# A change to a kernel

A Trainium2 kernel in raw Bass. Each change is traced through the code before it is run; then its result is given, and at the end why.

## The inputs

From the reference program:

~~~python
kernel_name = 'mk_cond_resid_d1_seqx_r2_babfcd'
_drawn_inputs = setup_inputs
def setup_inputs(seed: int=0):
    np.random.seed(seed)
    _w = jnp.asarray
    def _rec_inputs():
        import jax
        import jax.numpy as jnp
        _rk = jax.random.key(seed)
        x = 4.136e-05 + 0.9999 * jax.random.normal(jax.random.fold_in(_rk, 1), (128, 128, 512), jnp.float32)
        _lenS = 128 - jax.random.randint(jax.random.fold_in(_rk, 7), (128,), 0, max(1, 128 // 4) + 1, jnp.int32)
        _lenS2 = 128 - jax.random.randint(jax.random.fold_in(_rk, 8), (128,), 0, max(1, 128 // 4) + 1, jnp.int32)
        cond_1024 = -0.00499425 + 1.0058 * jax.random.normal(jax.random.fold_in(_rk, 11), (128, 512), jnp.float32)
        return (x, cond_1024)
    x, cond_1024 = _rec_inputs()
    def _L0_cond_setup():
        import jax, jax.numpy as jnp
        import numpy as np
        B, N, D, C = (32, 128, 512, 512)
        key = jax.random.key(seed)
        k1, k2, k3, k4 = jax.random.split(key, 4)
        scale = 1.0 / np.sqrt(D)
        return {'encoded_utterance': jax.random.normal(k1, (B, D), dtype=jnp.float32), 'element_embeddings': jax.random.normal(k2, (B, N, D), dtype=jnp.float32), 'weight_matrix': jax.random.normal(k3, (2 * D, C), dtype=jnp.float32) * scale, 'W_proj': jax.random.normal(k4, (D, D), dtype=jnp.float32) * scale, 'b_proj': jnp.zeros((D,), dtype=jnp.float32)}
    _L0_cond_all = _L0_cond_setup()
    _L0_cond_in = {k: v for k, v in _L0_cond_all.items() if k in ('weight_matrix', 'W_proj', 'b_proj')}
    del _L0_cond_all
    return {'x': x, 'cond_1024': cond_1024, 'L0_cond_weight_matrix': _L0_cond_in['weight_matrix'], 'L0_cond_W_proj': _L0_cond_in['W_proj'], 'L0_cond_b_proj': _L0_cond_in['b_proj']}
def setup_inputs(seed=0):
    import zlib
    import numpy as np
    out = dict(_drawn_inputs(seed))
    spreads = {'L0_cond_b_proj': (0.0, 0.1)}
    factors = {}
    for name, (base, spread) in spreads.items():
        noise = np.random.default_rng([zlib.crc32(name.encode()), seed]).standard_normal(out[name].shape)
        drawn = base * np.exp(spread * noise) if base else spread * noise
        out[name] = jnp.asarray(drawn.astype(out[name].dtype))
    for name, factor in factors.items():
        out[name] = (out[name] * factor).astype(out[name].dtype)
    return out
~~~

## The kernel

This version passes the check below. Parts that the changes do not touch are left out, as marked.

~~~python
from contextlib import ExitStack
import concourse.bass as bass
from concourse import mybir
F32 = mybir.dt.float32
F32R = mybir.dt.float32r
BF16 = mybir.dt.bfloat16
ALU = mybir.AluOpType
ACT = mybir.ActivationFunctionType
P = 128
# ... lines 10 to 18 stand in the diff
def build_cond_residual(nc, x, cond, weight_matrix, w_proj, b_proj, out):
    B, N, D = x.shape
    C = weight_matrix.shape[1]
    assert B == P and D == C == 4 * P
    NJ = D // P
    NM = B // Q
    T = TILES_PER_CHUNK
    H = C // 2
    TILE = NM * P
# ... lines 28 to 34 stand in the diff
    b_proj_dram = b_proj.rearrange("(p j) -> p j", j=NJ)
    x_dram = x.rearrange("(i m) n (q w) -> q i m n w", m=NM, q=NQ)
    with ExitStack() as ctx:
        def sb(name, shape, dt=F32):
            return ctx.enter_context(nc.sbuf_tensor(name, shape, dt))
        def sem(name):
            return ctx.enter_context(nc.semaphore(name))
        head_raw = sb("head_raw", [P, HEAD * TILE])
        quad_raw = [sb(f"quad_raw{s}", [P, QUAD * TILE]) for s in range(2)]
        work = [sb(f"work{s}", [P, 6 * S]) for s in range(2)]
        hi = [sb(f"hi{s}", [P, 7 * S], F32R) for s in range(2)]
        lo = [sb(f"lo{s}", [P, 7 * S], F32R) for s in range(2)]
        y = [sb(f"y{s}", [P, QUAD, C]) for s in range(2)]
        snap_rows = [sb(f"snap_rows{s}", [P, T * H]) for s in range(4)]
        snap2 = [rows[:, :].rearrange("p (t c) -> p t c", t=T) for rows in snap_rows[0:2]]
        snap5 = [rows[:, :].rearrange("p (t c) -> p t c", t=T) for rows in snap_rows[2:4]]
        w_e = sb("w_e", [P, NJ, C])
        w_hi = sb("w_hi", [P, NJ, C], F32R)
        w_lo = sb("w_lo", [P, NJ, C], F32R)
        t_hi = sb("t_hi", [P, 4, T, H], F32R)
        t_lo = sb("t_lo", [P, 4, T, H], F32R)
        w_proj_sb = sb("w_proj_sb", [P, NJ, C])
        w_u = sb("w_u", [P, NJ, C])
        b_proj_sb = sb("b_proj_sb", [P, NJ])
        cond_sb = sb("cond_sb", [B, D])
# ... lines 60 to 78 stand in the diff
        bias_psum = banks[3][:, 0, :]
        UP, A22, S1, S2, S3, S4 = 0, 2, 3, 4, 5, 6
        W_A22, W_S3, W_S2, W_S4 = 2, 3, 4, 5
        def slot(buf, at, count=1):
            return buf[:, at * S:(at + count) * S].rearrange("p (r b) -> p r b", b=P)
        a_up = [slot(work[s], 0, 2) for s in range(2)]
        a11 = [slot(work[s], 0) for s in range(2)]
        a12 = [slot(work[s], 1) for s in range(2)]
        a22 = [slot(work[s], W_A22) for s in range(2)]
        s3 = [slot(work[s], W_S3) for s in range(2)]
        s2 = [slot(work[s], W_S2) for s in range(2)]
# ... lines 90 to 112 stand in the diff
        ident_zeroed = sem("ident_zeroed")
        ident_ready = sem("ident_ready")
        cond_flipped = sem("cond_flipped")
        cond_ready = sem("cond_ready")
# ... lines 117 to 121 left out
        bias_copied = sem("bias_copied")
        bias_ready = sem("bias_ready")
        w_diag_ready = sem("w_diag_ready")
        w_hi_ready = [sem(f"w_hi_ready{j}") for j in range(NJ)]
        w_lo_ready = [sem(f"w_lo_ready{j}") for j in range(NJ)]
# ... lines 127 to 136 stand in the diff
        a21_turned = sem("a21_turned")
        a22_turned = sem("a22_turned")
        s1_ready = sem("s1_ready")
        s2_ready = sem("s2_ready")
        s3_ready = sem("s3_ready")
        s4_ready = sem("s4_ready")
        up_hi = sem("up_hi")
        a22_hi = sem("a22_hi")
        s1_hi = sem("s1_hi")
        s2_hi = sem("s2_hi")
# ... lines 147 to 151 left out
        s2_lo = sem("s2_lo")
# ... lines 153 to 162 left out
        b_seeded = sem("b_seeded")
        c_seeded = sem("c_seeded")
        snap2_taken = sem("snap2_taken")
        snap5_taken = sem("snap5_taken")
        c11_out = sem("c11_out")
        c12_out = sem("c12_out")
        c21_out = sem("c21_out")
        c22_out = sem("c22_out")
        b_end_seeded = sem("b_end_seeded")
        m2_end_done = sem("m2_end_done")
        c11_end_out = sem("c11_end_out")
        stored = [sem(f"stored{s}") for s in range(2)]
        last_stored = sem("last_stored")
        block = ctx.enter_context(nc.Block())
# ... lines 177 to 192 stand in the diff
                                 x_dram[q, :, :, bass.ds(HEAD + k * QUAD, QUAD), :]).then_inc(quad_loaded[p], 16)
            def load_direct(c):
                sp.dma_start(direct[:, c * T:(c + 1) * T, :],
                             x[:, c * T:(c + 1) * T, :]).then_inc(direct_loaded[c], 16)
            def load_w_e(n):
                sp.dma_start(w_e[:, 2 * n:2 * n + 2, :], w_e_dram[:, 2 * n:2 * n + 2, :]).then_inc(w_e_loaded[n], 16)
            sp.dma_start(cond_sb[:, :], cond).then_inc(cond_loaded, 16)
            for n in range(2):
                sp.dma_start(w_proj_sb[:, 2 * n:2 * n + 2, :],
                             w_proj_dram[:, 2 * n:2 * n + 2, :]).then_inc(w_proj_loaded[n], 16)
            load_direct(0)
            for n in range(2):
                load_w_e(n)
# ... lines 206 to 221 stand in the diff
                    load_quad(k + 2, p)
                if store:
                    sp.wait_ge(c12_out, k)
                    sp.wait_ge(c11_out, k)
                    sp.wait_ge(c21_out, k)
                    sp.dma_start(out[:, bass.ds(HEAD + (k - 1) * QUAD, QUAD), :],
                                 y[1 - p][:, :, :]).then_inc(stored[1 - p], 16)
            period(1, 1, True, True)
# ... lines 230 to 250 stand in the diff
            pool.memset(ident[:, :], 0.0).then_inc(ident_zeroed, 1)
# ... lines 252 to 282 stand in the diff
                pool.wait_ge(s3_hi, k + 1)
                pool.tensor_tensor(slot(lo[p], S3), s3[p], slot(hi[p], S3).bitcast(F32),
                                   ALU.subtract).then_inc(s3_lo, 1)
# ... lines 286 to 303 stand in the diff
            act.wait_ge(cond_flipped, 1)
            act.copy(cond_t[:, :, :], flip_psum).then_inc(cond_ready, 1)
            act.wait_ge(h_summed, 1)
            act.copy(h[:, :], h_psum).then_inc(h_ready, 1)
            for n in range(T):
                direct_hi(n)
# ... lines 310 to 340 stand in the diff
            def hi_s2(k, p, first):
                part(k, p, first, s2_ready, s2[p], S2, m6_done, s2_hi)
            def hi_a22(k, p, first):
                part(k, p, first, a22_turned, a22[p], A22, m4_done, a22_hi)
            def hi_s4(k, p, first):
                part(k, p, first, s4_ready, s4[p], S4, m3_done, s4_hi)
            def hi_s3(k, p, first):
# ... lines 348 to 361 stand in the diff
                act.copy(c_bank[p], bias_step[:, :].unsqueeze(1).to_broadcast([P, T, H])).then_inc(c_seeded, 1)
            def c21(k, p):
                act.wait_ge(m4_done, k + 1)
                act.copy(y[p][:, lower, left], a_bank[p]).then_inc(c21_out, 1)
# ... lines 366 to 372 stand in the diff
                early = first and p == 0
                if ahead:
                    seed_c(k + 1, 1 - p, early)
                    up(k + 1, 1 - p, early)
                act.wait_ge(m5_done, k + 1)
                if not first:
                    act.wait_ge(c22_out, k - 1)
                act.copy(snap5[p][:, :, :], c_bank[p]).then_inc(snap5_taken, 1)
                if not (first and p == 0):
                    c21(k - 1, 1 - p)
                if ahead:
                    seed_a(k + 1, 1 - p, early)
                    hi_s1(k + 1, 1 - p, early)
                act.wait_ge(m6_done, k + 1)
                if not first:
                    act.wait_ge(c12_out, k - 1)
                act.copy(snap2[p][:, :, :], a_bank[p]).then_inc(snap2_taken, 1)
                if ahead:
                    hi_s2(k + 1, 1 - p, early)
                    hi_a22(k + 1, 1 - p, early)
                    hi_s4(k + 1, 1 - p, early)
                    hi_s3(k + 1, 1 - p, early)
# ... lines 395 to 405 stand in the diff
            period(0, 0, True, True)
            period(1, 1, True, True)
# ... lines 408 to 488 stand in the diff
                dve.wait_ge(snap5_taken, k + 1)
                dve.tensor_tensor(y[p][:, lower, right], a_bank[p], snap5[p][:, :, :], ALU.add).then_inc(c22_out, 1)
            dve.memset(zeros[:, :], 0.0).then_inc(zeros_ready, 1)
            def add_identity(j):
                dve.wait_ge(w_e_loaded[j // 2], 16)
                diag = w_e[:, j, :].rearrange("p (a r) -> p a r", r=NJ)[:, :, j]
                dve.tensor_tensor(diag, diag, ident[:, :], ALU.add).then_inc(w_diag_ready, 1)
            def split_direct(n):
                dve.wait_ge(direct_hi_ready, n + 1)
                dve.tensor_tensor(x_lo[n // T][:, n % T, :, :], direct_psum[n % T],
                                  x_hi[n // T][:, n % T, :, :].bitcast(F32), ALU.subtract).then_inc(direct_lo_ready, 1)
            def split_w(j):
                dve.wait_ge(w_hi_ready[j], 1)
                dve.tensor_tensor(w_lo[:, j, :], w_e[:, j, :], w_hi[:, j, :].bitcast(F32),
                                  ALU.subtract).then_inc(w_lo_ready[j], 1)
            dve.wait_ge(ident_ready, 1)
            add_identity(0)
            dve.wait_ge(w_diag_ready, 1)
            dve.tensor_copy(w_hi[:, 0, :], w_e[:, 0, :]).then_inc(w_hi_ready[0], 1)
            split_direct(0)
            add_identity(1)
            split_direct(1)
            add_identity(2)
# ... lines 512 to 551 stand in the diff
                for _ in range(count):
                    pe.matmul(banks[3][:, 0, :], zeros[:, 0:P], zeros[:, :], start=True, stop=True)
            def flip(psum, cols, done):
                for j in range(NJ):
                    last = pe.transpose(psum[:, j, :], cols[:, j, :], ident[:, :])
                last.then_inc(done, 1)
            def by_j(rows):
# ... lines 559 to 566 left out
            for j in range(NJ):
                pe.wait_ge(w_proj_loaded[j // 2], 16)
                last = pe.matmul(h_psum, cond_t[:, j, :], w_proj_sb[:, j, :], start=(j == 0), stop=(j == NJ - 1))
            last.then_inc(h_summed, 1)
            for t in range(T):
                pe.wait_ge(direct_loaded[0], 16)
# ... lines 573 to 578 left out
            for j in range(NJ + 1):
                if j < NJ:
# ... lines 581 to 585 left out
                    for t in range(T):
                        if j == 0:
                            pe.wait_ge(direct_lo_ready, t + 1)
                        product(t, x_lo[0], w_hi, j)
                if j == NJ - 1:
                    for t in range(T):
                        pe.wait_ge(direct_loaded[1], 16)
                        flip(direct_psum[t], by_j(direct[:, T + t, :]), direct_flipped)
                if j > 0:
                    pe.wait_ge(w_lo_ready[j - 1], 1)
                    for t in range(T):
                        last = product(t, x_hi[0], w_lo, j - 1, last=(j == NJ))
            last.then_inc(multiplied, 1)
            def plain(c):
                for t in range(T):
                    for j in range(NJ):
                        pe.matmul(banks[c][:, t, :], x_hi[c][:, t, j, :], w_hi[:, j, :], start=(j == 0), stop=False)
                        pe.matmul(banks[c][:, t, :], x_hi[c][:, t, j, :], w_lo[:, j, :], start=False, stop=False)
# ... lines 604 to 623 stand in the diff
                    for j in range(T):
                        pe.matmul(psum[:, t, :], a_hi[:, 2 * j + t, :], b_hi[:, j, :], start=False, stop=False,
                                  skip_group_check=True)
                        pe.matmul(psum[:, t, :], a_hi[:, 2 * j + t, :], b_lo[:, j, :], start=False, stop=False,
                                  skip_group_check=True)
                        last = pe.matmul(psum[:, t, :], a_lo[:, 2 * j + t, :], b_hi[:, j, :], start=False,
                                         stop=(j == T - 1), skip_group_check=True)
                return last
            def b_of(w, e, cols):
                return w[:, 2 * e:2 * e + 2, cols]
            def m1(k, p):
                pe.wait_ge(up_lo, k + 1)
                pe.wait_ge(a_seeded, k + 1)
                three_passes(a_bank[p], slot(hi[p], UP), slot(lo[p], UP),
                             b_of(w_hi, 0, left), b_of(w_lo, 0, left)).then_inc(m1_done, 1)
            def m5(k, p):
                pe.wait_ge(s1_lo, k + 1)
                pe.wait_ge(c_seeded, k + 1)
                three_passes(c_bank[p], slot(hi[p], S1), slot(lo[p], S1), t_hi[:, 0], t_lo[:, 0]).then_inc(m5_done, 1)
            def m4(k, p):
                pe.wait_ge(a22_lo, k + 1)
                pe.wait_ge(c22_out, k + 1)
                three_passes(a_bank[p], slot(hi[p], A22), slot(lo[p], A22), t_hi[:, 3], t_lo[:, 3]).then_inc(m4_done, 1)
            def m6(k, p):
                pe.wait_ge(s2_lo, k + 1)
                pe.wait_ge(b_seeded, k + 1)
                three_passes(a_bank[p], slot(hi[p], S2), slot(lo[p], S2), t_hi[:, 1], t_lo[:, 1]).then_inc(m6_done, 1)
            def m2(k, p):
                three_passes(b_bank, slot(hi[p], UP + 1), slot(lo[p], UP + 1),
                             b_of(w_hi, 1, left), b_of(w_lo, 1, left)).then_inc(m2_done, 1)
            def m3(k, p):
                pe.wait_ge(s4_lo, k + 1)
                pe.wait_ge(snap5_taken, k + 1)
                three_passes(c_bank[p], slot(hi[p], S4), slot(lo[p], S4),
                             b_of(w_hi, 1, right), b_of(w_lo, 1, right)).then_inc(m3_done, 1)
            def m7(k, p):
                pe.wait_ge(s3_lo, k + 1)
                pe.wait_ge(snap2_taken, k + 1)
                three_passes(a_bank[p], slot(hi[p], S3), slot(lo[p], S3), t_hi[:, 2], t_lo[:, 2]).then_inc(m7_done, 1)
            def period(k, p, first):
                m1(k, p)
                if first:
                    pe.wait_ge(t_lo_ready, 1)
                m5(k, p)
                if not first:
                    m4(k - 1, 1 - p)
                if first:
                    pe.wait_ge(t_lo_ready, 2)
                m6(k, p)
                m2(k, p)
                m3(k, p)
                if first:
                    pe.wait_ge(t_lo_ready, 3)
                m7(k, p)
            period(0, 0, True)
            pe.wait_ge(t_lo_ready, 4)
            period(1, 1, False)
# ... lines 681 to 700 stand in the diff
    import numpy as np
    import concourse.bacc as bacc
    from concourse.bass_utils import run_bass_kernel_spmd
    nc = bacc.Bacc("TRN2", target_bir_lowering=False, num_devices=1)
# ... lines 705 to 713 left out
~~~

## The check

Each version is built for the chip and then run in the instruction-level simulator with its race detector on. The run must end, and the outputs must be finite and agree with the reference within bounds. A version can fail by a data race, a semaphore race, a deadlock, NaN or inf, wrong values, a read of memory that it has not written, or a refusal by the build. The simulator fills memory that was never written with NaN and refuses most reads of bytes that still belong to an earlier tile.

## Change 1, to the kernel above

~~~diff
--- before.py
+++ after.py
@@ -10,9 +10,8 @@
 Q = 32
 NQ = P // Q
 TILES_PER_CHUNK = 2
-HEAD_CHUNKS = 4
+HEAD_CHUNKS = 2
 QUAD = 4
-DIRECT = 2
 WARM_UP = 6
 WARM_ON = 3
 WARM_LATE = 2
@@ -28,7 +27,7 @@
     S = QUAD * P
     HEAD = HEAD_CHUNKS * T
     QUADS = (N - HEAD) // QUAD
-    assert T == 2 and HEAD == 2 * QUAD and HEAD + QUADS * QUAD == N and QUADS % 2 == 0
+    assert T == 2 and HEAD == QUAD and HEAD + QUADS * QUAD == N and QUADS % 2 == 1
     w_u_dram = weight_matrix[0:D, :].rearrange("(p j) c -> p j c", j=NJ)
     w_e_dram = weight_matrix[D:2 * D, :].rearrange("(p j) c -> p j c", j=NJ)
     w_proj_dram = w_proj.rearrange("(p j) c -> p j c", j=NJ)
@@ -60,19 +59,18 @@
         cond_t = sb("cond_t", [P, NJ, B])
         u_t = sb("u_t", [P, NJ, B])
         bias = sb("bias", [P, C])
+        t_sum = sb("t_sum", [P, 4, T, H])
         bias_step = sb("bias_step", [P, H])
         ident = sb("ident", [P, P])
         zeros = sb("zeros", [P, C], BF16)
         scratch = sb("scratch", [P, 1])
         banks = [ctx.enter_context(nc.psum_tensor(f"banks{s}", [P, T, C], F32)) for s in range(4)]
         def of_chunk(bufs, c):
-            return bufs[c // 2][:, c % 2 * T * S:(c % 2 + 1) * T * S].rearrange("p (t j b) -> p t j b", t=T, j=NJ)
-        x_t = [of_chunk(work, c) for c in range(HEAD_CHUNKS)]
+            return bufs[1][:, c * T * S:(c + 1) * T * S].rearrange("p (t j b) -> p t j b", t=T, j=NJ)
         x_hi = [of_chunk(hi, c) for c in range(HEAD_CHUNKS)]
         x_lo = [of_chunk(lo, c) for c in range(HEAD_CHUNKS)]
-        t_sum = [work[n // 2][:, (4 + n % 2) * S:(5 + n % 2) * S].rearrange("p (j c) -> p j c", j=T) for n in range(4)]
         h = snap_rows[0]
-        direct = head_raw[:, 0:DIRECT * T * TILE].rearrange("p (n d) -> p n d", n=DIRECT * T)
+        direct = head_raw[:, :].rearrange("p (n d) -> p n d", n=HEAD)
         direct_psum = [banks[2][:, t, :].rearrange("p (j b) -> p j b", j=NJ) for t in range(T)]
         flip_psum = banks[3][:, 1, :].rearrange("p (j b) -> p j b", j=NJ)
         h_psum = banks[3][:, 0, :]
@@ -90,23 +88,23 @@
         s4 = [slot(work[s], W_S4) for s in range(2)]
         def bank(n):
             return banks[n // 2][:, n % 2, :]
-        a21 = bank(0).rearrange("p (r b) -> p r b", b=P)
-        s1 = bank(1).rearrange("p (r b) -> p r b", b=P)
-        a_bank = [bank(2).rearrange("p (t c) -> p t c", t=T), bank(6).rearrange("p (t c) -> p t c", t=T)]
-        c_bank = [bank(3).rearrange("p (t c) -> p t c", t=T), bank(5).rearrange("p (t c) -> p t c", t=T)]
-        b_bank = bank(4).rearrange("p (t c) -> p t c", t=T)
-        b_bank_end = bank(7).rearrange("p (t c) -> p t c", t=T)
+        a21 = bank(4).rearrange("p (r b) -> p r b", b=P)
+        s1 = bank(5).rearrange("p (r b) -> p r b", b=P)
+        a_bank = [bank(6).rearrange("p (t c) -> p t c", t=T), bank(2).rearrange("p (t c) -> p t c", t=T)]
+        c_bank = [bank(1).rearrange("p (t c) -> p t c", t=T), bank(3).rearrange("p (t c) -> p t c", t=T)]
+        b_bank = bank(0).rearrange("p (t c) -> p t c", t=T)
+        b_bank_end = c_bank[1]
         left, right = slice(0, H), slice(H, C)
         upper, lower = slice(0, T), slice(T, 2 * T)
         cond_loaded = sem("cond_loaded")
         w_proj_loaded = [sem(f"w_proj_loaded{n}") for n in range(2)]
         b_proj_loaded = sem("b_proj_loaded")
         w_e_loaded = [sem(f"w_e_loaded{n}") for n in range(2)]
-        direct_loaded = [sem(f"direct_loaded{c}") for c in range(DIRECT)]
+        direct_loaded = [sem(f"direct_loaded{c}") for c in range(HEAD_CHUNKS)]
         direct_flipped = sem("direct_flipped")
         direct_hi_ready = sem("direct_hi_ready")
         w_u_loaded = sem("w_u_loaded")
-        head_loaded = [sem(f"head_loaded{n}") for n in range(HEAD_CHUNKS)]
+        first_loaded = [sem(f"first_loaded{n}") for n in range(2)]
         quad_loaded = [sem(f"quad_loaded{s}") for s in range(2)]
         zeros_ready = sem("zeros_ready")
         scratch_written = sem("scratch_written")
@@ -127,10 +125,7 @@
         t_summed = sem("t_summed")
         t_hi_ready = sem("t_hi_ready")
         t_lo_ready = sem("t_lo_ready")
-        turned = sem("turned")
-        head_hi_ready = sem("head_hi_ready")
         direct_lo_ready = sem("direct_lo_ready")
-        head_lo_ready = sem("head_lo_ready")
         multiplied = sem("multiplied")
         evacuated = sem("evacuated")
         up_turned = sem("up_turned")
@@ -177,16 +172,16 @@
         LOADS = NQ * 16
         def raw_rows(buf, count):
             return buf[:, 0:count * TILE].rearrange("p (m n w) -> p m n w", m=NM, n=count)
-        def head_chunk(c):
-            return head_raw[:, c * T * TILE:(c + 1) * T * TILE].rearrange("p (m n w) -> p m n w", m=NM, n=T)
+        def first_half(n):
+            return quad_raw[0][:, n * T * TILE:(n + 1) * T * TILE].rearrange("p (m n w) -> p m n w", m=NM, n=T)
         def stores_before(k, p):
-            return (k - p) * 8 + 16
+            return (k + p) * 8
         @block.sync
         def _(sp):
-            def load_head(c):
+            def load_first(n):
                 for q in range(NQ):
-                    sp.dma_start(head_chunk(c)[Q * q:Q * (q + 1)],
-                                 x_dram[q, :, :, c * T:(c + 1) * T, :]).then_inc(head_loaded[c], 16)
+                    sp.dma_start(first_half(n)[Q * q:Q * (q + 1)],
+                                 x_dram[q, :, :, HEAD + n * T:HEAD + (n + 1) * T, :]).then_inc(first_loaded[n], 16)
             def load_quad(k, p):
                 for q in range(NQ):
                     sp.dma_start(raw_rows(quad_raw[p], QUAD)[Q * q:Q * (q + 1)],
@@ -206,16 +201,13 @@
             load_direct(1)
             sp.dma_start(b_proj_sb[:, :], b_proj_dram).then_inc(b_proj_loaded, 16)
             sp.dma_start(w_u[:, :, :], w_u_dram).then_inc(w_u_loaded, 16)
-            load_head(2)
-            load_head(3)
-            load_quad(0, 0)
+            load_first(0)
+            load_first(1)
             load_quad(1, 1)
-            sp.wait_ge(evacuated, 2)
-            sp.dma_start(out[:, 0:QUAD, :], y[0][:, :, :]).then_inc(stored[0], 16)
             sp.wait_ge(a22_turned, 1)
             load_quad(2, 0)
             sp.wait_ge(evacuated, HEAD_CHUNKS)
-            sp.dma_start(out[:, QUAD:2 * QUAD, :], y[1][:, :, :]).then_inc(stored[1], 16)
+            sp.dma_start(out[:, 0:HEAD, :], y[1][:, :, :]).then_inc(stored[1], 16)
             def period(k, p, load, store):
                 if load:
                     sp.wait_ge(a22_turned, k + 1)
@@ -230,21 +222,22 @@
             with sp.Fori(1, QUADS // 2 - 1) as it:
                 for p in range(2):
                     period(it * 2 + p, p, True, True)
-            period(QUADS - 2, 0, False, True)
-            period(QUADS - 1, 1, False, True)
+            period(QUADS - 3, 0, True, True)
+            period(QUADS - 2, 1, False, True)
+            period(QUADS - 1, 0, False, True)
             n = N - QUAD
             sp.wait_ge(c11_out, QUADS)
-            sp.dma_start(out[:, n, left], y[1][:, 0, left]).then_inc(last_stored, 16)
+            sp.dma_start(out[:, n, left], y[0][:, 0, left]).then_inc(last_stored, 16)
             sp.wait_ge(c22_out, QUADS)
-            sp.dma_start(out[:, n + T:n + QUAD, right], y[1][:, lower, right]).then_inc(last_stored, 16)
+            sp.dma_start(out[:, n + T:n + QUAD, right], y[0][:, lower, right]).then_inc(last_stored, 16)
             sp.wait_ge(c12_out, QUADS)
-            sp.dma_start(out[:, n:n + T, right], y[1][:, upper, right]).then_inc(last_stored, 16)
+            sp.dma_start(out[:, n:n + T, right], y[0][:, upper, right]).then_inc(last_stored, 16)
             sp.wait_ge(c21_out, QUADS)
-            sp.dma_start(out[:, n + T:n + QUAD, left], y[1][:, lower, left]).then_inc(last_stored, 16)
+            sp.dma_start(out[:, n + T:n + QUAD, left], y[0][:, lower, left]).then_inc(last_stored, 16)
             sp.wait_ge(c11_end_out, 1)
-            sp.dma_start(out[:, n + 1, left], y[1][:, 1, left]).then_inc(last_stored, 16)
-            sp.wait_ge(stored[0], 16 * (QUADS // 2 + 1))
-            sp.wait_ge(stored[1], 16 * (QUADS // 2))
+            sp.dma_start(out[:, n + 1, left], y[0][:, 1, left]).then_inc(last_stored, 16)
+            sp.wait_ge(stored[0], 16 * (QUADS // 2))
+            sp.wait_ge(stored[1], 16 * (QUADS // 2 + 1))
             sp.wait_ge(last_stored, 16 * 5)
         @block.gpsimd
         def _(pool):
@@ -252,31 +245,29 @@
             pool.wait_ge(ident_zeroed, 1)
             pool.affine_select(out=ident[:, :], in_=ident[:, :], compare_op=ALU.not_equal, fill=1.0,
                                base=0, pattern=[[-1, P]], channel_multiplier=1).then_inc(ident_ready, 1)
-            b_of = w_e[:, :, :].rearrange("p (e j) (h c) -> p e h j c", e=2, h=2)
-            b11, b12, b21, b22 = b_of[:, 0, 0], b_of[:, 0, 1], b_of[:, 1, 0], b_of[:, 1, 1]
-            pool.wait_ge(w_lo_ready[NJ - 1], 1)
-            pool.tensor_tensor(t_sum[0], b12, b11, ALU.subtract).then_inc(t_summed, 1)
-            pool.tensor_tensor(t_sum[2], b22, b12, ALU.subtract).then_inc(t_summed, 1)
-            pool.wait_ge(t_summed, 1)
-            pool.tensor_tensor(t_sum[1], b22, t_sum[0], ALU.subtract).then_inc(t_summed, 1)
-            pool.wait_ge(t_summed, 3)
-            pool.tensor_tensor(t_sum[3], b21, t_sum[1], ALU.subtract).then_inc(t_summed, 1)
+            def split_t(n):
+                pool.wait_ge(t_hi_ready, n + 1)
+                pool.tensor_tensor(t_lo[:, n, :, :], t_sum[:, n, :, :], t_hi[:, n, :, :].bitcast(F32),
+                                   ALU.subtract).then_inc(t_lo_ready, 1)
             for n in range(4):
-                pool.wait_ge(t_hi_ready, n + 1)
-                pool.tensor_tensor(t_lo[:, n, :, :], t_sum[n], t_hi[:, n, :, :].bitcast(F32),
-                                   ALU.subtract).then_inc(t_lo_ready, 1)
-            for c in range(2, HEAD_CHUNKS):
-                pool.wait_ge(head_hi_ready, c - 1)
-                pool.tensor_tensor(x_lo[c], x_t[c], x_hi[c].bitcast(F32), ALU.subtract).then_inc(head_lo_ready, 1)
-            def prepare(k, p):
+                split_t(n)
+            def prepare(k, p, first=False):
                 pool.wait_ge(up_hi, k + 1)
                 pool.tensor_tensor(slot(lo[p], UP, 2), a_up[p], slot(hi[p], UP, 2).bitcast(F32),
                                    ALU.subtract).then_inc(up_lo, 1)
-                pool.wait_ge(s2_ready, k + 1)
-                pool.tensor_tensor(s4[p], a12[p], s2[p], ALU.subtract).then_inc(s4_ready, 1)
-                pool.wait_ge(s2_hi, k + 1)
-                pool.tensor_tensor(slot(lo[p], S2), s2[p], slot(hi[p], S2).bitcast(F32),
-                                   ALU.subtract).then_inc(s2_lo, 1)
+                def sum_s4():
+                    pool.wait_ge(s2_ready, k + 1)
+                    pool.tensor_tensor(s4[p], a12[p], s2[p], ALU.subtract).then_inc(s4_ready, 1)
+                def split_s2():
+                    pool.wait_ge(s2_hi, k + 1)
+                    pool.tensor_tensor(slot(lo[p], S2), s2[p], slot(hi[p], S2).bitcast(F32),
+                                       ALU.subtract).then_inc(s2_lo, 1)
+                if first:
+                    split_s2()
+                    sum_s4()
+                else:
+                    sum_s4()
+                    split_s2()
                 pool.wait_ge(s4_hi, k + 1)
                 pool.tensor_tensor(slot(lo[p], S4), s4[p], slot(hi[p], S4).bitcast(F32),
                                    ALU.subtract).then_inc(s4_lo, 1)
@@ -286,18 +277,16 @@
                 pool.wait_ge(a22_hi, k + 1)
                 pool.tensor_tensor(slot(lo[p], A22), a22[p], slot(hi[p], A22).bitcast(F32),
                                    ALU.subtract).then_inc(a22_lo, 1)
-            prepare(0, 0)
+            prepare(0, 0, True)
             prepare(1, 1)
             with pool.Fori(1, QUADS // 2) as it:
                 for p in range(2):
                     prepare(it * 2 + p, p)
+            prepare(QUADS - 1, 0)
         @block.scalar
         def _(act):
             act.wait_ge(zeros_ready, 1)
             act.activation(scratch[:, :], zeros[:, 0:1], ACT.Gelu).then_inc(scratch_written, 1)
-            def head_hi(c):
-                act.wait_ge(turned, c - 1)
-                act.copy(x_hi[c], x_t[c]).then_inc(head_hi_ready, 1)
             def direct_hi(n):
                 act.wait_ge(direct_flipped, n + 1)
                 act.copy(x_hi[n // T][:, n % T, :, :], direct_psum[n % T]).then_inc(direct_hi_ready, 1)
@@ -310,31 +299,32 @@
             for j in range(1, NJ):
                 act.wait_ge(w_diag_ready, j + 1)
                 act.copy(w_hi[:, j, :], w_e[:, j, :]).then_inc(w_hi_ready[j], 1)
-            for n in range(T, DIRECT * T):
-                direct_hi(n)
             act.wait_ge(h_flipped, 1)
             act.wait_ge(b_proj_loaded, 16)
             for j in range(NJ):
                 last = act.activation(u_t[:, j, :], flip_psum[:, j, :], ACT.Gelu, bias=b_proj_sb[:, j:j + 1])
             last.then_inc(u_ready, 1)
-            for n in range(4):
-                act.wait_ge(t_summed, 4)
-                act.copy(t_hi[:, n, :, :], t_sum[n]).then_inc(t_hi_ready, 1)
-            head_hi(2)
-            head_hi(3)
+            def hi_t(n):
+                act.wait_ge(t_summed, (1, 3, 2, 4)[n])
+                act.copy(t_hi[:, n, :, :], t_sum[:, n, :, :]).then_inc(t_hi_ready, 1)
+            hi_t(0)
+            for n in range(T, HEAD):
+                direct_hi(n)
+            for n in range(1, 4):
+                hi_t(n)
             def up(k, p, first):
                 act.wait_ge(up_turned, k + 1)
-                if first:
-                    act.wait_ge(multiplied, 2 * p + 1)
-                else:
+                if not first:
                     act.wait_ge(m2_done, k - 1)
+                elif p == 1:
+                    act.wait_ge(multiplied, HEAD_CHUNKS)
                 act.copy(slot(hi[p], UP, 2), a_up[p]).then_inc(up_hi, 1)
             def part(k, p, first, ready, source, at, used, done):
                 act.wait_ge(ready, k + 1)
-                if first:
-                    act.wait_ge(multiplied, 2 * p + 2)
-                else:
+                if not first:
                     act.wait_ge(used, k - 1)
+                elif p == 1:
+                    act.wait_ge(multiplied, HEAD_CHUNKS)
                 act.copy(slot(hi[p], at), source).then_inc(done, 1)
             def hi_s1(k, p, first):
                 part(k, p, first, s1_ready, s1, S1, m5_done, s1_hi)
@@ -348,14 +338,15 @@
                 part(k, p, first, s3_ready, s3[p], S3, m7_done, s3_hi)
             def seed_a(k, p, first):
                 if first:
-                    act.wait_ge(evacuated, (2, 4)[p])
-                    act.wait_ge(bias_copied, 1)
+                    act.wait_ge(bias_ready, 1)
+                    if p == 1:
+                        act.wait_ge(evacuated, HEAD_CHUNKS)
                 else:
                     act.wait_ge(c21_out, k - 1)
                 act.copy(a_bank[p], bias[:, left].unsqueeze(1).to_broadcast([P, T, H])).then_inc(a_seeded, 1)
             def seed_c(k, p, first):
                 if first:
-                    act.wait_ge(evacuated, (2, 3)[p])
+                    act.wait_ge(evacuated, p + 1)
                     act.wait_ge(bias_ready, 1)
                 else:
                     act.wait_ge(c12_out, k - 1)
@@ -366,7 +357,7 @@
             def period(k, p, first, ahead):
                 act.wait_ge(m1_done, k + 1)
                 if first and p == 0:
-                    act.wait_ge(evacuated, 3)
+                    act.wait_ge(evacuated, 1)
                 else:
                     act.wait_ge(c11_out, k)
                 act.copy(b_bank, a_bank[p]).then_inc(b_seeded, 1)
@@ -395,11 +386,11 @@
                 act.wait_ge(m2_done, k + 1)
                 act.wait_ge(stored[p], stores_before(k, p))
                 act.copy(y[p][:, upper, left], b_bank).then_inc(c11_out, 1)
+            up(0, 0, True)
             seed_a(0, 0, True)
-            seed_c(0, 0, True)
-            up(0, 0, True)
             hi_a22(0, 0, True)
             hi_s1(0, 0, True)
+            seed_c(0, 0, True)
             hi_s2(0, 0, True)
             hi_s3(0, 0, True)
             hi_s4(0, 0, True)
@@ -408,81 +399,91 @@
             with act.Fori(1, QUADS // 2 - 1) as it:
                 for p in range(2):
                     period(it * 2 + p, p, False, True)
-            period(QUADS - 2, 0, False, True)
+            period(QUADS - 3, 0, False, True)
+            period(QUADS - 2, 1, False, True)
             end = QUADS - 1
             act.wait_ge(m1_done, QUADS)
             act.wait_ge(c11_out, end)
-            act.copy(b_bank[:, 0, :], a_bank[1][:, 0, :]).then_inc(b_seeded, 1)
-            act.copy(b_bank_end[:, 1, :], a_bank[1][:, 1, :]).then_inc(b_end_seeded, 1)
+            act.copy(b_bank[:, 0, :], a_bank[0][:, 0, :]).then_inc(b_seeded, 1)
+            act.wait_ge(c12_out, end)
+            act.copy(b_bank_end[:, 1, :], a_bank[0][:, 1, :]).then_inc(b_end_seeded, 1)
             act.wait_ge(m5_done, QUADS)
             act.wait_ge(c22_out, end - 1)
-            act.copy(snap5[1][:, :, :], c_bank[1]).then_inc(snap5_taken, 1)
-            c21(end - 1, 0)
+            act.copy(snap5[0][:, :, :], c_bank[0]).then_inc(snap5_taken, 1)
+            c21(end - 1, 1)
             act.wait_ge(m6_done, QUADS)
             act.wait_ge(c12_out, end - 1)
-            act.copy(snap2[1][:, :, :], a_bank[1]).then_inc(snap2_taken, 1)
+            act.copy(snap2[0][:, :, :], a_bank[0]).then_inc(snap2_taken, 1)
             act.wait_ge(m2_done, QUADS)
-            act.wait_ge(stored[1], stores_before(end, 1))
-            act.copy(y[1][:, 0, left], b_bank[:, 0, :]).then_inc(c11_out, 1)
-            c21(end, 1)
+            act.wait_ge(stored[0], stores_before(end, 0))
+            act.copy(y[0][:, 0, left], b_bank[:, 0, :]).then_inc(c11_out, 1)
+            c21(end, 0)
             act.wait_ge(m2_end_done, 1)
-            act.copy(y[1][:, 1, left], b_bank_end[:, 1, :]).then_inc(c11_end_out, 1)
+            act.copy(y[0][:, 1, left], b_bank_end[:, 1, :]).then_inc(c11_end_out, 1)
         @block.vector
         def _(dve):
             def transpose(out_, in_):
                 return dve.transpose(out_, in_)
-            def turn_chunk(c):
-                dve.wait_ge(head_loaded[c], LOADS)
-                for t in range(T):
-                    last = transpose(x_t[c][:, t, :, :].rearrange("p j (i m) -> p m j i", m=NM),
-                                     head_chunk(c)[:, :, t, :].rearrange("p m (k j) -> p m j k", k=Q))
-                last.then_inc(turned, 1)
             def evacuate(c):
                 dve.wait_ge(multiplied, c + 1)
-                dve.tensor_tensor(y[c // 2][:, c % 2 * T:(c % 2 + 1) * T, :], banks[c][:, :, :],
+                dve.tensor_tensor(y[1][:, c * T:(c + 1) * T, :], banks[c][:, :, :],
                                   bias[:, :].unsqueeze(1).to_broadcast([P, T, C]), ALU.add).then_inc(evacuated, 1)
-            def turn_quad(k, p, first):
-                dve.wait_ge(quad_loaded[p], (k - p) * (LOADS // 2) + LOADS)
-                rows = raw_rows(quad_raw[p], QUAD)
-                high = rows[:, :, upper, :].rearrange("p m n (k j) -> p m j (n k)", k=Q)
-                low = rows[:, :, lower, :].rearrange("p m n (k j) -> p m j (n k)", k=Q)
-                by_block = "p (j r) (i m) -> p m j (r i)"
+            by_block = "p (j r) (i m) -> p m j (r i)"
+            def raw_tiles(p, n, first):
+                if first and p == 0:
+                    rows = first_half(n)
+                else:
+                    rows = raw_rows(quad_raw[p], QUAD)[:, :, n * T:(n + 1) * T, :]
+                return rows.rearrange("p m n (k j) -> p m j (n k)", k=Q)
+            def turn_up(k, p, first):
+                if first and p == 0:
+                    dve.wait_ge(first_loaded[0], LOADS)
+                else:
+                    dve.wait_ge(quad_loaded[p], (k + p) * (LOADS // 2))
                 if not first:
                     dve.wait_ge(s4_ready, k - 1)
-                elif p == 1:
-                    dve.wait_ge(head_lo_ready, 1)
-                transpose(a_up[p].rearrange(by_block, r=T, m=NM), high).then_inc(up_turned, 1)
+                transpose(a_up[p].rearrange(by_block, r=T, m=NM), raw_tiles(p, 0, first)).then_inc(up_turned, 1)
+            def turn_low(k, p, first):
+                low = raw_tiles(p, 1, first)
                 if first and p == 0:
-                    dve.wait_ge(evacuated, 1)
+                    dve.wait_ge(first_loaded[1], LOADS)
+                    dve.wait_ge(direct_lo_ready, HEAD)
                 else:
                     dve.wait_ge(s3_ready, k)
                 transpose(a21.rearrange(by_block, r=T, m=NM), low[:, :, 0:2, :]).then_inc(a21_turned, 1)
                 if not first:
                     dve.wait_ge(a22_lo, k - 1)
-                elif p == 1:
-                    dve.wait_ge(head_lo_ready, 2)
                 transpose(a22[p].rearrange(by_block, r=T, m=NM), low[:, :, 2:4, :]).then_inc(a22_turned, 1)
-            def combine_quad(k, p, first):
+            def sum_s1(k, p, first):
                 dve.wait_ge(a21_turned, k + 1)
                 dve.wait_ge(a22_turned, k + 1)
                 if not (first and p == 0):
                     dve.wait_ge(s1_lo, k)
                     dve.wait_ge(s2_ready, k)
                 dve.tensor_tensor(s1, a21, a22[p], ALU.add).then_inc(s1_ready, 1)
+            def sum_s3(k, p, first):
                 dve.wait_ge(up_turned, k + 1)
                 if not first:
                     dve.wait_ge(s3_lo, k - 1)
                 dve.tensor_tensor(s3[p], a11[p], a21, ALU.subtract).then_inc(s3_ready, 1)
+            def sum_s2(k, p):
+                dve.wait_ge(s1_ready, k + 1)
+                dve.wait_ge(up_turned, k + 1)
+                dve.tensor_tensor(s2[p], s1, a11[p], ALU.subtract).then_inc(s2_ready, 1)
+            def split_s1(k, p):
                 dve.wait_ge(s1_hi, k + 1)
-                if first:
-                    dve.wait_ge(t_lo_ready, 2 * p + 2)
-                dve.tensor_tensor(s2[p], s1, a11[p], ALU.subtract).then_inc(s2_ready, 1)
                 dve.tensor_tensor(slot(lo[p], S1), s1, slot(hi[p], S1).bitcast(F32),
                                   ALU.subtract).then_inc(s1_lo, 1)
-            def c12(k, p):
+            def combine_quad(k, p, first):
+                sum_s1(k, p, first)
+                sum_s3(k, p, first)
+                sum_s2(k, p)
+                split_s1(k, p)
+            def c12(k, p, first=False):
                 dve.wait_ge(m3_done, k + 1)
                 dve.wait_ge(snap2_taken, k + 1)
-                dve.wait_ge(stored[p], stores_before(k, p))
+                if not (first and p == 0):
+                    dve.wait_ge(stored[p], stores_before(k, p))
                 dve.tensor_tensor(y[p][:, upper, right], c_bank[p], snap2[p][:, :, :], ALU.add).then_inc(c12_out, 1)
             def c22(k, p):
                 dve.wait_ge(m7_done, k + 1)
@@ -512,40 +513,51 @@
             add_identity(3)
             for j in range(NJ):
                 split_w(j)
-            for n in range(T, DIRECT * T):
+            b_of = w_e[:, :, :].rearrange("p (e j) (h c) -> p e h j c", e=2, h=2)
+            b11, b12, b21, b22 = b_of[:, 0, 0], b_of[:, 0, 1], b_of[:, 1, 0], b_of[:, 1, 1]
+            dve.wait_ge(w_diag_ready, NJ)
+            dve.tensor_tensor(t_sum[:, 0, :, :], b12, b11, ALU.subtract).then_inc(t_summed, 1)
+            dve.tensor_tensor(t_sum[:, 2, :, :], b22, b12, ALU.subtract).then_inc(t_summed, 1)
+            dve.wait_ge(t_summed, 1)
+            dve.tensor_tensor(t_sum[:, 1, :, :], b22, t_sum[:, 0, :, :], ALU.subtract).then_inc(t_summed, 1)
+            dve.wait_ge(t_summed, 3)
+            dve.tensor_tensor(t_sum[:, 3, :, :], b21, t_sum[:, 1, :, :], ALU.subtract).then_inc(t_summed, 1)
+            for n in range(T, HEAD):
                 split_direct(n)
-            turn_chunk(2)
-            turn_chunk(3)
+            turn_up(0, 0, True)
             dve.wait_ge(bias_summed, 1)
             dve.tensor_copy(bias[:, :], bias_psum).then_inc(bias_copied, 1)
             dve.wait_ge(bias_copied, 1)
             dve.tensor_tensor(bias_step[:, :], bias_psum[:, right], bias[:, left], ALU.subtract).then_inc(bias_ready, 1)
+            turn_low(0, 0, True)
+            sum_s1(0, 0, True)
             evacuate(0)
+            sum_s2(0, 0)
+            split_s1(0, 0)
+            sum_s3(0, 0, True)
             evacuate(1)
-            turn_quad(0, 0, True)
-            combine_quad(0, 0, True)
-            evacuate(2)
-            turn_quad(1, 1, True)
-            evacuate(3)
-            def period(k, p, first, ahead):
+            turn_up(1, 1, True)
+            turn_low(1, 1, True)
+            def period(k, p, first):
                 if not (first and p == 0):
                     c22(k - 1, 1 - p)
-                if ahead:
-                    early = first and p == 0
-                    if not early:
-                        turn_quad(k + 1, 1 - p, early)
-                    combine_quad(k + 1, 1 - p, early)
-                c12(k, p)
-            period(0, 0, True, True)
-            period(1, 1, True, True)
+                early = first and p == 0
+                if not early:
+                    turn_up(k + 1, 1 - p, False)
+                    turn_low(k + 1, 1 - p, False)
+                combine_quad(k + 1, 1 - p, early)
+                c12(k, p, first)
+            period(0, 0, True)
+            period(1, 1, True)
             with dve.Fori(1, QUADS // 2 - 1) as it:
                 for p in range(2):
-                    period(it * 2 + p, p, False, True)
-            period(QUADS - 2, 0, False, True)
-            c22(QUADS - 2, 0)
-            dve.wait_ge(stored[1], stores_before(QUADS - 1, 1))
-            c22(QUADS - 1, 1)
-            c12(QUADS - 1, 1)
+                    period(it * 2 + p, p, False)
+            period(QUADS - 3, 0, False)
+            period(QUADS - 2, 1, False)
+            c22(QUADS - 2, 1)
+            dve.wait_ge(stored[0], stores_before(QUADS - 1, 0))
+            c22(QUADS - 1, 0)
+            c12(QUADS - 1, 0)
         @block.tensor
         def _(pe):
             def warm(count):
@@ -604,20 +616,18 @@
                         last = pe.matmul(banks[c][:, t, :], x_lo[c][:, t, j, :], w_hi[:, j, :], start=False,
                                          stop=(j == NJ - 1))
                     yield last
-            pe.wait_ge(direct_lo_ready, DIRECT * T)
-            *_, last = plain(1)
-            last.then_inc(multiplied, 1)
             pe.wait_ge(w_u_loaded, 16)
             pe.wait_ge(u_ready, 1)
             for j in range(NJ):
                 last = pe.matmul(bias_psum, u_t[:, j, :], w_u[:, j, :], start=(j == 0), stop=(j == NJ - 1))
             last.then_inc(bias_summed, 1)
-            pe.wait_ge(head_lo_ready, 1)
-            *_, last = plain(2)
-            last.then_inc(multiplied, 1)
-            pe.wait_ge(head_lo_ready, 2)
-            pe.wait_ge(bias_ready, 1)
-            *_, last = plain(3)
+            pe.wait_ge(direct_lo_ready, HEAD)
+            for t in range(T):
+                for j in range(NJ):
+                    pe.matmul(banks[1][:, t, :], x_hi[1][:, t, j, :], w_hi[:, j, :], start=(j == 0), stop=False)
+                    pe.matmul(banks[1][:, t, :], x_hi[1][:, t, j, :], w_lo[:, j, :], start=False, stop=False)
+                    last = pe.matmul(banks[1][:, t, :], x_lo[1][:, t, j, :], w_hi[:, j, :], start=False,
+                                     stop=(j == NJ - 1))
             last.then_inc(multiplied, 1)
             def three_passes(psum, a_hi, a_lo, b_hi, b_lo, tiles=range(T)):
                 for t in tiles:
@@ -681,20 +691,21 @@
             with pe.Fori(1, QUADS // 2 - 1) as it:
                 for p in range(2):
                     period(it * 2 + p, p, False)
-            period(QUADS - 2, 0, False)
+            period(QUADS - 3, 0, False)
+            period(QUADS - 2, 1, False)
             def m2_end(psum, t):
-                return three_passes(psum, slot(hi[1], UP + 1), slot(lo[1], UP + 1),
+                return three_passes(psum, slot(hi[0], UP + 1), slot(lo[0], UP + 1),
                                     b_of(w_hi, 1, left), b_of(w_lo, 1, left), [t])
             end = QUADS - 1
-            m1(end, 1)
-            m5(end, 1)
-            m4(end - 1, 0)
+            m1(end, 0)
+            m5(end, 0)
+            m4(end - 1, 1)
             pe.wait_ge(b_end_seeded, 1)
-            m6(end, 1)
+            m6(end, 0)
             m2_end(b_bank, 0).then_inc(m2_done, 1)
-            m7(end, 1)
-            m3(end, 1)
-            m4(end, 1)
+            m7(end, 0)
+            m3(end, 0)
+            m4(end, 0)
             m2_end(b_bank_end, 1).then_inc(m2_end_done, 1)
 _INS = ["x", "cond_1024", "L0_cond_weight_matrix", "L0_cond_W_proj", "L0_cond_b_proj"]
 def kernel(**inputs):
~~~

### Trace

1. The hunks, in order.
- Constants: `HEAD_CHUNKS` 4 to 2, `DIRECT` gone, HEAD = 4, QUADS = 31 (odd).
- SBUF: new `t_sum`; `x_t` gone; `x_hi`, `x_lo` moved into `hi[1]`, `lo[1]`; `direct` is all of `head_raw`.
- PSUM: a21 = 4, s1 = 5, a_bank = 6/2, c_bank = 1/3, b_bank = 0, `b_bank_end = c_bank[1]`.
- Semaphores: `first_loaded` replaces `head_loaded`; `turned`, `head_hi_ready`, `head_lo_ready` removed.
- Sync: `load_first`, `stores_before` = (k+p)*8, tail in y[0].
- Pool: t sums removed, first-quad order altered, extra `prepare`.
- ACT: `hi_t`, first-quad waits, seeds, tail.
- DVE: t sums added, `combine_quad` split, start-up reordered, tail parities swapped.
- PE: bias before chunk 1, tail parities swapped.

2. Space. `head_raw` falls from 8*512*4 = 16384 B to 8192 B; `t_sum` adds 4*2*256*4 = 8192 B. The net change is zero.

3. Loop counts. Sync: k = 1, then `it` 1..13 gives k = 2..27, then 28, 29, 30. Loads run for k = 1..28, giving quads 3..30, plus quads 1 and 2 earlier. Stores cover quads 0..29 and the tail covers quad 30 in y[0]. Pool: 0, 1, 2..29, 30. DVE periods 0..29 prepare quads 1..30. PE periods 0..29 and then the tail. All agree.

4. Do the thresholds match? `quad_loaded[1]` for k = 1 wants (1+1)*32 = 64, one load of 4 DMAs. `quad_loaded[0]` for k = 2 wants 64; its first load is quad 2. `stores_before(2, 0)` = 16 (quad 0), `(1, 1)` = 16 (head), `(29, 1)` = 240 (head plus quads 1..27, 15 stores), `(30, 0)` = 240 (quads 0..28). The final waits are 15 and 16 stores. Exact.

5. Can quad 0 overwrite the head? `of_chunk` uses `bufs[1]`, 2S per chunk, so `hi[0]`, `lo[0]` are free and `up(0, 0, True)` needs no `multiplied` wait. For quad 1, `act.wait_ge(multiplied, HEAD_CHUNKS)` precedes each write to `hi[1]`, and the Pool and DVE writes to `lo[1]` follow the matching hi semaphore. `work[1]` no longer holds head data.

6. PSUM hand-over. Bank 4 was `direct_psum[0]`; `dve.wait_ge(direct_lo_ready, HEAD)` precedes the a21 transpose, and each split followed its ACT copy. Bank 6 was `bias_psum`; `seed_a(0,0)` waits `bias_ready`, after both DVE reads. Banks 0 and 1 wait `evacuated` 1, banks 2 and 3 wait 2. The seeded accumulation needs written bits set: the head matmuls and the bias matmul wrote all 512 columns of banks 0-3 and 6.

7. Producers of `t_sum`. DVE increments `t_summed` for entries 0, 2, 1, 3; `hi_t` waits (1, 3, 2, 4), so n = 1 waits the third and n = 2 the second. `dve.wait_ge(w_diag_ready, NJ)` covers the diagonals. Closed.

8. Start-up cycle? ACT: u_ready, `hi_t(0)`, `direct_hi(2)`, `(3)`, `hi_t(1..3)`, `up`, `seed_a`, `hi_a22`, `hi_s1`, `seed_c`, `hi_s2`, `hi_s3`, `hi_s4`. DVE: t sums, splits, `turn_up`, bias, `turn_low`, `sum_s1`, `evacuate(0)`, `sum_s2`, `split_s1`. `split_s1` needs `hi_s1`, which needs only `s1_ready`, already given; `seed_c` needs `evacuated` 1, given before `split_s1`. Pool's `split_s2` needs `hi_s2`, which needs `s2_ready`, given by DVE without Pool. PE issues the bias matmuls before its `direct_lo_ready` wait. No cycle on the printed lines.

9. Tail with `b_bank_end` on bank 3. ACT waits `c12_out` 30, so `c12(29)` has read bank 3 and m3(29) is finished; no later seed targets bank 3. `c12(29)` needs `snap2_taken` 30, from ACT's period 29, so ACT is not waiting on itself. PE waits `b_end_seeded` before `m6(30)` overwrites a_bank[0]. `c22(30)` comes ahead of `c12(30)`, after `wait_ge(stored[0], 240)`. Closed.

10. The removed block in `combine_quad`. Before: `dve.wait_ge(s1_hi, k + 1)`, then `sum_s2`, then `split_s1`. After: `sum_s2` holds `wait_ge(s1_ready, k + 1)` and `wait_ge(up_turned, k + 1)`; the `s1_hi` wait has moved into `split_s1`, behind it. First question: does `s2[p]` still wait for its older readers? For k = 2, `turn_low` waited `a22_lo` 1, which Pool gives at the end of `prepare(0)`, after `sum_s4` and `split_s2`; `split_s2` itself followed `s2_hi`. The write to `s2[p]` is safe.

11. Second question on the same move: who else reads s1, bank 5? `hi_s1` on ACT is `part(k, p, first, s1_ready, s1, S1, ...)`, so ACT's copy starts on `s1_ready` k+1 and increments `s1_hi`. DVE's `sum_s2` takes `s1` as its input and, beside DVE's own `up_turned`, needs only `s1_ready` k+1 too. For k = 0 ACT wakes on `s1_ready` 1 while DVE goes through `evacuate(0)` to `sum_s2`; for k = 1, 2, 30 DVE goes through `sum_s3` to `sum_s2`. In steady state `hi_s1` additionally waits `m5_done`, a PE event that does not depend on this quad's `sum_s2`.

12. Does another path order the two? ACT to DVE would be `s1_hi`, now waited only after `sum_s2`. DVE to ACT would be `s2_ready`, waited by `hi_s2`, behind `hi_s1` in ACT's queue. `s3_ready` is also waited after `hi_s1`. `seed_a` before `hi_s1` waits on nothing `sum_s2` signals. So the ACT read and the DVE read of bank 5, all 128 partitions, are unordered for every quad.

13. Is read against read a fault? The Trainium skill's PSUM page says two different engines on one bank and quadrant at once raise `PSUM_COLLISION`, ScalarE read with VectorE read included, and that colliding reads return wrong data. No other new pair of this kind appears: `split_s1` still waits `s1_hi`, and `direct_psum` reads are chained through `direct_hi_ready`.

14. Weighing. Space, counts, start-up, aliasing and tail close. What remains is the bank 5 pair, present on each of 31 quads and unordered on every schedule. Whether the detector reports two reads is the one uncertainty; the bank rule counts them as a conflict. The forecast is a PSUM bank conflict between `hi_s1` and `sum_s2`, first at quad 0 or 1.

Verdict before the run: it fails with a data race (chance of passing: 33 in 100).

### Result

The version failed with a data race.

~~~text
PsumBankConflict: PSUM bank conflict (core 0): DVE READ(banks2) and the earlier Activation READ(banks2) both use PSUM bank 5, partitions 0-31, and nothing orders them: the earlier instruction is Activation instruction #22 and engine DVE is only synchronized with Activation instructions through #15.
Prior Instruction I-341 : ACT TensorCopy wait:S[s1_ready]>=1 out=[dt.float32r@hi0_set+1536:[[3584, 128], [1, 512]]] in=[dt.float32@banks2_set+512:[[1024, 128], [1, 512]]]  update:S[s1_hi]++1
Current Instruction I-658 : DVE TensorTensor wait:S[up_turned]>=1 out=[dt.float32@work0_set+2048:[[3072, 128], [1, 512]]] in=[dt.float32@banks2_set+512:[[1024, 128], [1, 512]], dt.float32@work0_set:[[3072, 128], [1, 512]]] op=AluOpType.subtract  update:S[s2_ready]++1
Prior Instruction Traceback:
  File
~~~

## Trying a fix

Steps 11 to 13 found this fault: I-341 is the ACT copy in `hi_s1`, I-658 the DVE subtract in `sum_s2`, both reading `s1` in bank 5. DVE knows ACT only through #15, the copy is #22. `sum_s2` needs the `s1_hi` wait back. The traceback is cut.

~~~diff
--- before.py
+++ after.py
@@ -468,5 +468,5 @@
                 dve.tensor_tensor(s3[p], a11[p], a21, ALU.subtract).then_inc(s3_ready, 1)
             def sum_s2(k, p):
-                dve.wait_ge(s1_ready, k + 1)
+                dve.wait_ge(s1_hi, k + 1)
                 dve.wait_ge(up_turned, k + 1)
                 dve.tensor_tensor(s2[p], s1, a11[p], ALU.subtract).then_inc(s2_ready, 1)
~~~

`s1_hi` at k + 1 follows both the write of `s1` and the ACT read, so it replaces the `s1_ready` wait for all 31 quads. At quad 0 `hi_s1` stands ahead of `seed_c` and needs only events that DVE gives before `sum_s2`. Later, `split_s1` already made the same wait directly behind it, and neither `hi_s1` nor what stands ahead of it in ACT's queue waits for this quad's `s2_ready`, so no cycle arises. Counts and space stay. The remaining risk is a fault hidden behind the first, chiefly in the tail. Chance of passing: 86 in 100.

The patched version passed the check.

The run passed, as forecast: with `dve.wait_ge(s1_hi, k + 1)` in `sum_s2` the two reads of bank 5 are ordered for every quad, and no second fault showed. The patch cures the fault; the patched version was not run on a chip. It gives up the freedom of the subtraction to run before or during the ACT copy. The same wait in `split_s1` is now redundant and harmless. No other printed place needs mending.

## Why change 1 failed

Before the change, `dve.wait_ge(s1_hi, k + 1)` stood ahead of the subtraction. On a chip the two reads could raise `PSUM_COLLISION` and return wrong data whenever they overlap; this kernel was not run on a chip.

The trace in hindsight. Steps 10 to 13 decided it, and they hold. The message names the pair at quad 0, inside the trace's "first at quad 0 or 1".

Recounted: `stores_before(30, 0)` = 30*8 = 240 = 15 stores; `(29, 1)` = 30*8 = 240; the `quad_loaded` thresholds at quads 1 and 2 = 64; quads 0 to 30.

The result settles the open doubt of step 14: the detector does report read against read. The patched version, which differs only in that `sum_s2` waits `s1_hi` in place of `s1_ready`, bears out the closings on space, counts and tail as far as the check reaches. Step 8 claimed no cycle only on the printed lines, since some PE lines are left out; the run that passed met none.

To carry over. When a wait is moved past an instruction that reads or writes PSUM, check whether that wait also kept another engine's access to the same bank and quadrant apart, since the bank rule covers reads and writes alike, two reads included, even where no data dependence exists.
